# A change to a kernel

A Trainium2 kernel in raw Bass. Each change is traced through the code before it is run; then its result is given, and at the end why.

## The inputs

From the reference program:

~~~python
kernel_name = 'mk_prb_d1_jaxref_r4_b26716'
_drawn_inputs = setup_inputs
def setup_inputs(seed: int=0):
    np.random.seed(seed)
    _w = jnp.asarray
    def _L0_attn_setup():
        import jax, jax.numpy as jnp
        import numpy as np
        import math
        D_MODEL = 512
        NUM_HEADS = 16
        HEAD_DIM = D_MODEL // NUM_HEADS
        key = jax.random.key(seed)
        k_x, k_wqkv, k_bqkv, k_wo, k_bo = jax.random.split(key, 5)
        B, S = (2, 512)
        scale = 1.0 / math.sqrt(D_MODEL)
        return {'x': jax.random.normal(k_x, (B, S, D_MODEL), dtype=jnp.float32), 'w_qkv': jax.random.normal(k_wqkv, (3 * D_MODEL, D_MODEL), dtype=jnp.float32) * scale, 'b_qkv': jax.random.normal(k_bqkv, (3 * D_MODEL,), dtype=jnp.float32) * 0.01, 'w_out': jax.random.normal(k_wo, (D_MODEL, D_MODEL), dtype=jnp.float32) * scale, 'b_out': jax.random.normal(k_bo, (D_MODEL,), dtype=jnp.float32) * 0.01}
    _L0_attn_in = _L0_attn_setup()
    def _L0_ffn_setup():
        import jax, jax.numpy as jnp
        import numpy as np
        HIDDEN = 512
        INTER = 1408
        B, S = (2, 512)
        def _ternary(key, shape):
            return jax.random.randint(key, shape, -1, 2).astype(jnp.float32)
        key = jax.random.key(seed)
        ks = jax.random.split(key, 7)
        x = jax.random.normal(ks[0], (B, S, HIDDEN), dtype=jnp.float32)
        gate_w = _ternary(ks[1], (INTER, HIDDEN))
        up_w = _ternary(ks[2], (INTER, HIDDEN))
        down_w = _ternary(ks[3], (HIDDEN, INTER))
        gate_s = jax.random.uniform(ks[4], (INTER,), minval=0.01, maxval=0.1, dtype=jnp.float32)
        up_s = jax.random.uniform(ks[5], (INTER,), minval=0.01, maxval=0.1, dtype=jnp.float32)
        down_s = jax.random.uniform(ks[6], (HIDDEN,), minval=0.01, maxval=0.1, dtype=jnp.float32)
        return {'x': x, 'gate_w': gate_w, 'up_w': up_w, 'down_w': down_w, 'gate_s': gate_s, 'up_s': up_s, 'down_s': down_s}
    _L0_ffn_in = _L0_ffn_setup()
    _d = {'L0_attn_x': _L0_attn_in['x'], 'L0_attn_w_qkv': _L0_attn_in['w_qkv'], 'L0_attn_b_qkv': _L0_attn_in['b_qkv'], 'L0_attn_w_out': _L0_attn_in['w_out'], 'L0_attn_b_out': _L0_attn_in['b_out'], 'L0_ffn_gate_w': _L0_ffn_in['gate_w'], 'L0_ffn_up_w': _L0_ffn_in['up_w'], 'L0_ffn_down_w': _L0_ffn_in['down_w'], 'L0_ffn_gate_s': _L0_ffn_in['gate_s'], 'L0_ffn_up_s': _L0_ffn_in['up_s'], 'L0_ffn_down_s': _L0_ffn_in['down_s']}
    _x0 = _d['L0_attn_x']
    _d['L0_attn_x'] = jax.random.normal(jax.random.fold_in(jax.random.key(seed), 1), (16, 512, 512), dtype=_x0.dtype)
    del _x0
    return _d
def setup_inputs(seed=0):
    import zlib
    import numpy as np
    out = dict(_drawn_inputs(seed))
    spreads = {}
    factors = {'L0_attn_b_qkv': 8.0, 'L0_attn_b_out': 8.0}
    for name, (base, spread) in spreads.items():
        noise = np.random.default_rng([zlib.crc32(name.encode()), seed]).standard_normal(out[name].shape)
        drawn = base * np.exp(spread * noise) if base else spread * noise
        out[name] = jnp.asarray(drawn.astype(out[name].dtype))
    for name, factor in factors.items():
        out[name] = (out[name] * factor).astype(out[name].dtype)
    return out
~~~

## The kernel

This version passes the check below. Parts that the changes do not touch are left out, as marked.

~~~python
from contextlib import ExitStack
import concourse.bass as bass
from concourse import mybir
ACT = mybir.ActivationFunctionType
ALU = mybir.AluOpType
AX = mybir.AxisListType
F32 = mybir.dt.float32
F16 = mybir.dt.float16
I32 = mybir.dt.int32
D = 512
S = 512
NG = 4
HPG = 4
INTER = 1408
NI = INTER // 128
EPS = 1e-5
XS = 2.0 ** 11
WS = 2.0 ** 13
QS = 2.0 ** 4
PS = 2.0 ** 15
HS = 2.0 ** 4
MASK = -1.0e30
U = 10
NSB = 4
NHT = 14
NSTAT = 8
class Waits:
    def __init__(self, eng):
        self.eng = eng
        self.seen = {}
    def wait_ge(self, sem, value):
        if value > self.seen.get(sem.name, 0):
            self.eng.wait_ge(sem, value)
            self.seen[sem.name] = value
def fused_block(nc, x, w_qkv, b_qkv, w_out, b_out, gate, up, down, gate_s, up_s, down_s, out):
    B = x.shape[0]
    args = (B, x, w_qkv, b_qkv, w_out, b_out, gate, up, down, gate_s, up_s, down_s, out)
    with ExitStack() as ctx:
        flag = fast_path(nc, ctx, *args)
        general = nc.values_load(flag[0:1, 0:1], min_val=0, max_val=3)
    with nc.If(general > 0), ExitStack() as ctx:
        general_path(nc, ctx, *args)
    nc.end_ifs()
def segs(u):
    p, k = divmod(u, 5)
    if k < 2:
        return [(2 * p + k, 3, 0)]
    if k < 4:
        return [(2 * p + k - 2, 2, 0), (2 * p + k - 2, 0, 384)]
    return [(2 * p, 1, 0), (2 * p + 1, 1, 256)]
def fast_path(nc, ctx, B, x, w_qkv, b_qkv, w_out, b_out, gate, up, down, gate_s, up_s, down_s, out):
    sb = lambda name, shape, dt: ctx.enter_context(nc.sbuf_tensor(name, shape, dt))
    sem = lambda name: ctx.enter_context(nc.semaphore(name))
    NGRP = 4 * B
    NU = U * NGRP
    NF = 2 * NI * B
# ... lines 57 to 66 left out
    def carve(n):
        parts[0] += n
        return small[:, parts[0] - n:parts[0]]
    bq, gsh, cis, half, ones = (carve(n) for n in (12, NI, NI, 1, 1))
    st_m, st_s, st_r, most, fl = (carve(n) for n in (2 * NSTAT, 2 * NSTAT, 2 * NSTAT, 20, 5))
    lst = [carve(9) for _ in range(4)]
    tests = carve(6 * NI)
    miss, peak = tests[:, 0:3 * NI], tests[:, 3 * NI:6 * NI]
    flag, flag_i = fl[0:1, 0:4], fl[0:1, 4:5].bitcast(I32)
    flag_p = lst[0]
    xnT = [sb(f"xnT{i}", [128, 8, 512], F16) for i in range(2)]
    vv = sb("vv", [128, 2, 4, 512], F16)
    q32 = [sb(f"q32_{i}", [128, 512], F32) for i in range(2)]
    qkp = [sb(f"qkp{i}", [128, 4, 512], F16) for i in range(2)]
    stk = [sb(f"stk{i}", [96, 4, 2, 512], F16) for i in range(2)]
    phl = [[sb(f"phl{i}", [128, 2, 2, 128 * (i + 1)], F16)] for i in range(3)]
    phl.append([sb(f"phl3_{p}", [128, 2, 2, 512], F16) for p in range(2)])
    pt = [sb(f"pt{i}", [128, 52, 128], F16) for i in range(2)]
    ft = [sb(f"ft{i}", [128, 256], F32) for i in range(3)]
    fh = [sb(f"fh{i}", [128, 256], F32) for i in range(3)]
    ht = sb("ht", [128, NHT, 2, 256], F16)
    x0 = [ht[:, NHT - 8 + 2 * t:NHT - 6 + 2 * t].rearrange("p a b c -> p (a b c)").bitcast(F32) for t in range(4)]
    att = sb("att", [128, 2, 4, 512], F16)
    res = [sb(f"res{i}", [128, 512], F32) for i in range(4)]
    dtmp = q32[0]
    xin = [sb(f"xin{i}", [128, 512], F32) for i in range(2)]
    xhl = [sb(f"xhl{i}", [128, 2, 512], F16) for i in range(2)]
    bank = [ctx.enter_context(nc.psum_tensor(f"bank{i}", [128, 512], F32)) for i in range(8)]
    s_s, s_qk, s_v, s_av, s_o, s_gu, s_dn, s_oe, s_flag = (sem("s_" + n) for n in ("s", "qk", "v", "av", "o", "gu", "dn", "oe", "flag"))
    a_exp, a_rec, a_hi, a_q32, a_vh, a_a32, a_ft, a_up, a_xh, a_w, a_wo, a_ms = (sem("a_" + n) for n in ("exp", "rec", "hi", "q32", "vh", "a32", "ft", "up", "xh", "w", "wo", "ms"))
    v_max, v_rc, v_lo, v_fa, v_fh, v_vl, v_oy, v_dd = (sem("v_" + n) for n in ("max", "rc", "lo", "fa", "fh", "vl", "oy", "dd"))
    v_bn, v_bna, v_var, v_xs, v_xl, v_w, v_wo, v_peak, v_most, v_chk, v_end = (
        sem("v_" + n) for n in ("bn", "bna", "var", "xs", "xl", "w", "wo", "peak", "most", "chk", "end"))
    p_qh, p_ql, p_ah, p_al, p_fm, p_hh, p_fl, p_res, p_dy = (sem("p_" + n) for n in ("qh", "ql", "ah", "al", "fm", "hh", "fl", "res", "dy"))
    p_rs, p_xh, p_w, p_ne, p_zero, p_set = (sem("p_" + n) for n in ("rs", "xh", "w", "ne", "zero", "set"))
    d_small = [sem(f"d_small{i}") for i in range(5)]
    d_w = [sem(f"d_w{i}") for i in range(12)]
    d_ffn = [sem(f"d_ffn{i}") for i in range(15)]
    d_x0 = [sem(f"d_x0{i}") for i in range(4)]
    d_xin = [sem(f"d_xin{i}") for i in range(2)]
    d_xT = [sem(f"d_xT{i}") for i in range(4)]
    d_stk = [sem(f"d_stk{i}") for i in range(4)]
    d_pt = [[sem(f"d_pt{i}")] for i in range(3)] + [[sem(f"d_pt3_{p}") for p in range(2)]]
    d_res = [sem(f"d_res{i}") for i in range(4)]
    d_last = sem("d_last")
    d_y = [sem(f"d_y{i}") for i in range(4)]
    F_WIN = ((2, 2, 4, 5), (0, 2, 4, 5, 8), (0, 2, 4, 5, 7, 8), (0, 0, 2, 3, 4, 5, 8))
    F_FIRST = 1
# ... lines 115 to 123 left out
    AV_K, QK_K = 4, (3, 6)
# ... lines 125 to 163 left out
    LAST = NU + 6
    early_bank = [bank[i] for i in (4, 5, 0, 1)]
    job_bank, job_free, drained = {}, {}, []
    def job(name, drain, value):
        j = len(drained)
        job_bank[name] = bank[6 + j % 2]
        job_free[name] = drained[j - 2] if j > 1 else None
        drained.append((drain, value))
# ... lines 172 to 185 left out
            b, hf, tp = v_at[n]
            job(("v", b, hf, tp), v_vl, 4 * b + 2 * hf + tp + 1)
        if n in o_at:
            job(("o", *o_at[n]), v_oy, 4 * o_at[n][0] + o_at[n][1] + 1)
    pair = lambda t, i: t[:, 2 * i:2 * i + 2, :].rearrange("p a b -> p (a b)").bitcast(F32)
    stage = [res[i][:, :] for i in range(4)]
    stage += [pair(att[:, i // 2], i % 2) for i in range(4)]
    stage += [pair(xnT[1], i) for i in range(4)]
    zeros = pt[1][:, 0:4, :].rearrange("p a b -> p (a b)")
    part = lambda qt, j: phl[qt][j // 2 if qt == 3 else 0]
    flat = lambda w: w.rearrange("p a b -> p (a b)")
    chunks = (8, 9, 0, 4, 1, 5, 10, 11, 2, 6, 3, 7)
    NCH = len(chunks)
    ready = {("wqkv", m): (v_w, n + 1) for n, m in enumerate(chunks)}
    ffn_loads, ffn_sem = [], {}
    for lo, hi in ((0, 1), (1, 3), (3, 5), (5, 7), (7, 9), (9, 11)):
        ffn_loads += [("wg", lo, hi), ("wu", lo, hi)]
    ffn_loads += [("wd", 0, 4), ("wd", 4, 8), ("wd", 8, 11)]
    for i, (name, lo, hi) in enumerate(ffn_loads):
        for k in range(lo, hi):
            ready[name, k] = (d_ffn[i], 16)
    ffn_load_at = {1: (12,), 3: (13,), 5: (14,)}
    for k in range(4):
        ready["wout", k] = (v_wo, k + 1)
    def xn_waits(w, b, tiles=(0, 1, 2, 3)):
        for t in tiles:
            w.wait_ge(d_xT[t], 16 * (b + 1))
    def tensor_program(eng):
        w = Waits(eng)
        mm = lambda o, lhs, rhs, start, stop, **k: eng.matmul(o, lhs, rhs, start=start, stop=stop, skip_group_check=True, **k)
        def scores(n):
            G, u = divmod(n, U)
            st, bk = stk[G % 2], bank[n % NSB]
            w.wait_ge(d_stk[2 * (G % 2) + u // 5], 96 * (G // 2 + 1))
            w.wait_ge(v_lo, n - NSB + 1)
            for j, qt, off in segs(u):
                W = 128 * (qt + 1)
                i = mm(bk[:, off:off + W], st[:, j, 0, 128 * qt:128 * qt + 128], st[:, j, 1, 0:W], True, True)
            i.then_inc(s_s, 1)
        def job_bank_free(name):
            if job_free[name]:
                w.wait_ge(*job_free[name])
            return job_bank[name]
        def qk(G, c):
            b, g = divmod(G, 4)
            m, xt = g + 4 * c, xnT[b % 2]
            w.wait_ge(*ready["wqkv", m])
            xn_waits(w, b)
            bk = job_bank_free(("qk", G, c))
            for kt in range(4):
                for wp, xp in ((0, 0), (0, 1), (1, 0)):
                    i = mm(bk[:, :], wqkv[:, wp, m, kt], xt[:, 4 * xp + kt], kt == 0 and not wp and not xp, kt == 3 and wp == 1)
            i.then_inc(s_qk, 1)
        def v(b, hf, tp):
            xt = xnT[b % 2]
            w.wait_ge(*ready["wqkv", 8 + 2 * hf])
            w.wait_ge(*ready["wqkv", 9 + 2 * hf])
            xn_waits(w, b, (2 * tp, 2 * tp + 1))
            bk = job_bank_free(("v", b, hf, tp))
            for tl in range(2):
                for kt in range(4):
                    for wp, xp in ((0, 0), (1, 0), (0, 1)):
                        i = mm(bk[:, 256 * tl:256 * tl + 256], xt[:, 4 * xp + kt, 128 * (2 * tp + tl):128 * (2 * tp + tl) + 128],
                               wqkv[:, wp, 8 + 2 * hf:10 + 2 * hf, kt], kt == 0 and not wp and not xp, kt == 3 and xp == 1)
            i.then_inc(s_v, 1)
        def av(G):
            b, g = divmod(G, 4)
            for qt in range(3):
# ... lines 254 to 258 left out
            for kt in range(4):
                for k, (vp, pp) in enumerate(((0, 0), (1, 0), (0, 1))):
                    for j in range(4):
                        step = 12 + 2 * (j % 2) + pp
                        a = step * kt + 2 * (j % 2) + pp + kt
                        i = mm(bk[32 * j:32 * j + 32, 128 * kt:512], vv[:, vp, kt, 128 * g + 32 * j:128 * g + 32 * j + 32],
                               pt[j // 2][:, a:a + step * (3 - kt) + 1:step, :], kt == 0 and k == 0, kt == 3 and k == 2,
                               tile_position=(0, 32 * j))
            i.then_inc(s_av, 1)
        def out_products(bk, t, lo, hi):
            prods = [(kt, ap, wp) for kt in range(4) for ap, wp in ((0, 0), (0, 1), (1, 0))]
            for kt, ap, wp in prods[lo:hi]:
                i = mm(bk[:, :], att[:, ap, kt, 128 * t:128 * t + 128], wout[:, wp, kt], kt == 0 and not ap and not wp, kt == 3 and ap == 1)
            return i
        def o(b, t):
            for k in range(4):
                w.wait_ge(*ready["wout", k])
            w.wait_ge(p_al, 4 * b + 4)
            bk = job_bank_free(("o", b, t))
            out_products(bk, t, 0, 12).then_inc(s_o, 1)
        def gate_up(f):
            b, c = divmod(f, 2 * NI)
            hf, k = divmod(c, NI)
            xt, bk = xnT[b % 2], bank[4 + f % 2]
            w.wait_ge(*ready["wg", k])
            w.wait_ge(*ready["wu", k])
            xn_waits(w, b)
            if f >= 2 and f % 2 == 0:
                w.wait_ge(v_fh, f // 2)
            if f >= 2 and f % 2:
                w.wait_ge(v_fa, f - 1)
            for z, wt in enumerate((wg, wu)):
                for kt in range(4):
                    for xp in range(2):
                        i = mm(bk[:, 256 * z:256 * z + 256], wt[:, k, kt], xt[:, 4 * xp + kt, 256 * hf:256 * hf + 256],
                               kt == 0 and xp == 0, kt == 3 and xp == 1)
            i.then_inc(s_gu, 1)
        def down_product(b, t):
            f0 = 22 * b + 11 * (t // 2)
            for k in range(NI):
                w.wait_ge(*ready["wd", k])
            w.wait_ge(p_fl, f0 + NI)
            bk = job_bank_free(("d", b, t))
            for k in range(NI):
                for pp in range(2):
                    i = mm(bk[:, :], ht[:, (f0 + k) % NHT, pp, 128 * (t % 2):128 * (t % 2) + 128], wd[:, k],
                           k == 0 and pp == 0, k == NI - 1 and pp == 1)
            i.then_inc(s_dn, 1)
        def keep_busy(bk, count):
            for _ in range(count):
                mm(bk[:, :], zeros[:, 0:128], zeros[:, :], True, True)
        w.wait_ge(p_zero, 1)
        keep_busy(bank[0], 40)
        v(0, 0, 0)
        qk(0, 0)
        qk(0, 1)
        v(0, 0, 1)
        qk(1, 0)
        qk(1, 1)
        for f in range(F_FIRST):
            gate_up(f)
        keep_busy(bank[0], 11)
        for n in range(LAST):
            if n < NU:
                scores(n)
            if NU <= n < NU + 4:
                t = n - NU
                w.wait_ge(p_al, 4 * B - 1)
                w.wait_ge(v_fh, NF // 2)
                w.wait_ge(v_fa, NF)
                if t >= 2:
                    w.wait_ge(v_lo, NU - 5 + t)
                out_products(early_bank[t], t, 0, 9).then_inc(s_oe, 1)
            if n in d_at:
                down_product(*d_at[n])
# ... lines 334 to 341 left out
            for f in f_at.get(n, ()):
                gate_up(f)
        w.wait_ge(s_oe, 4)
        w.wait_ge(v_lo, NU)
        keep_busy(bank[2], 12)
        w.wait_ge(p_al, 4 * B)
        for t in range(4):
            out_products(early_bank[t], t, 9, 12).then_inc(s_o, 1)
        w.wait_ge(v_chk, 1)
        w.wait_ge(v_lo, NU)
        eng.matmul(bank[3][0:1, 0:3], ones[:, :], flag_p[:, 0:3], start=True, stop=True).then_inc(s_flag, 1)
    def scalar_program(eng):
        w = Waits(eng)
        def weight(n):
            w.wait_ge(d_w[n], 16)
            eng.activation(flat(wqkv[:, 0, chunks[n]]), stage[n], ACT.Copy, scale=WS).then_inc(a_w, 1)
        def wout_high(k):
            w.wait_ge(d_xin[k % 2], 16 * xin_turn["wout", k])
            eng.activation(wout[:, 0, k], xin[k % 2][:, :], ACT.Copy, scale=WS).then_inc(a_wo, 1)
        def count_misses(c):
            w.wait_ge(p_ne, c + 1)
            eng.activation(xin[c % 2][:, :], xin[c % 2][:, :], ACT.Abs, accum_out=miss[:, c:c + 1]).then_inc(a_ms, 1)
        def tanh(f):
            k = f % NI
            w.wait_ge(p_set, 7)
            if f >= 3:
                w.wait_ge(*((p_fm, (f - 1) // 2) if f % 2 == 0 else (v_fh, (f - 1) // 2)))
            w.wait_ge(s_gu, f + 1)
            eng.activation(ft[f % 3][:, :], bank[4 + f % 2][:, 0:256], ACT.Tanh, scale=gsh[:, k:k + 1]).then_inc(a_ft, 1)
            if f % 2:
                w.wait_ge(p_set, 8)
                w.wait_ge(p_fl, f - 2)
                eng.activation(fh[f % 3][:, :], bank[4 + f % 2][:, 256:512], ACT.Copy, scale=cis[:, k:k + 1]).then_inc(a_up, 1)
        def drain_qk(G, c):
            m = G % 4 + 4 * c
            w.wait_ge(p_set, 7)
            w.wait_ge(p_ql, 2 * G + c)
            w.wait_ge(s_qk, 2 * G + c + 1)
            eng.activation(q32[1][:, :], job_bank["qk", G, c][:, :], ACT.Identity, bias=bq[:, m:m + 1],
                           scale=QS / (XS * WS)).then_inc(a_q32, 1)
        def drain_av(G):
            g = G % 4
            w.wait_ge(p_al, G)
            w.wait_ge(p_dy, ds_ahead[G])
            w.wait_ge(s_av, G + 1)
            eng.activation(q32[0][:, :], job_bank["av", G][:, :], ACT.Identity, bias=bq[:, 8 + g:9 + g], scale=1.0 / PS).then_inc(a_a32, 1)
        def v_high(b, hf, tp):
            psum = job_bank["v", b, hf, tp][:, :].rearrange("p (a f) -> p a f", a=2)
            if b:
                w.wait_ge(s_av, 4 * (b - 1) + 2 * hf + 2)
            w.wait_ge(s_v, 4 * b + 2 * hf + tp + 1)
            eng.activation(vv[:, 0, 2 * tp:2 * tp + 2, 256 * hf:256 * hf + 256], psum, ACT.Copy, scale=QS / (XS * WS)).then_inc(a_vh, 1)
        def high(n):
            G, u = divmod(n, U)
            pb = bank[n % NSB]
            if n < 2:
                w.wait_ge(d_xT[2], 16)
                w.wait_ge(d_xT[3], 16)
            for j, qt, off in segs(u):
                w.wait_ge(*((d_pt[3][j // 2], 16 * G) if qt == 3 else (d_pt[qt][0], 16 * (2 * G + j // 2))))
            if n % 2 == 0:
                c0 = 2 * (n % NSTAT)
                w.wait_ge(v_rc, n // 2 + 1)
                eng.activation(st_r[:, c0:c0 + 4], st_r[:, c0:c0 + 4], ACT.Copy, scale=PS).then_inc(a_rec, 1)
            w.wait_ge(a_rec, n // 2 + 1)
            for k, (j, qt, off) in enumerate(segs(u)):
                c, W = 2 * (n % NSTAT) + k, 128 * (qt + 1)
                i = eng.activation(part(qt, j)[:, j % 2, 0], pb[:, off:off + W], ACT.Copy, scale=st_r[:, c:c + 1])
            i.then_inc(a_hi, 1)
        def exponent(n):
            pb = bank[n % NSB]
            w.wait_ge(v_max, n + 1)
            for k, (j, qt, off) in enumerate(segs(n % U)):
                c, W = 2 * (n % NSTAT) + k, 128 * (qt + 1)
                i = eng.activation(pb[:, off:off + W], pb[:, off:off + W], ACT.Exp, bias=st_m[:, c:c + 1], scale=-1.0,
                                   accum_out=st_s[:, c:c + 1])
            i.then_inc(a_exp, 1)
        for t in range(4):
            hl = xhl[t][:, 0] if t < 2 else phl[3][0][:, t - 2, 0]
            w.wait_ge(v_xs, t + 1)
            eng.activation(hl, x0[t], ACT.Copy).then_inc(a_xh, 1)
            weight(t)
        for n in range(4, 7):
            weight(n)
        v_high(0, 0, 0)
        weight(7)
        drain_qk(0, 0)
        weight(8)
        drain_qk(0, 1)
        weight(9)
        v_high(0, 0, 1)
        weight(10)
# ... lines 434 to 455 left out
    def vector_program(eng):
        w = Waits(eng)
        def weight_low(n):
            w.wait_ge(a_w, n + 1)
            m = chunks[n]
            eng.scalar_tensor_tensor(flat(wqkv[:, 1, m]), stage[n], WS, flat(wqkv[:, 0, m]), ALU.mult, ALU.subtract).then_inc(v_w, 1)
        def wout_low(k):
            w.wait_ge(a_wo, k + 1)
            eng.scalar_tensor_tensor(wout[:, 1, k], xin[k % 2][:, :], WS, wout[:, 0, k], ALU.mult, ALU.subtract).then_inc(v_wo, 1)
        def statistics(i, t, xi):
            st = lst[t]
            eng.bn_stats(st[:, 0:6], xi).then_inc(v_bn, 1)
            w.wait_ge(v_bn, i + 1)
            eng.bn_aggr(st[:, 6:8], st[:, 0:6]).then_inc(v_bna, 1)
            w.wait_ge(v_bna, i + 1)
            eng.tensor_scalar(st[:, 5:6], st[:, 7:8], EPS, 1.0 / (XS * XS), op0=ALU.add, op1=ALU.mult).then_inc(v_var, 1)
        def scaled(i, t, xi):
            st = lst[t]
            w.wait_ge(p_rs, i + 1)
            eng.tensor_scalar(xi, xi, st[:, 6:7], st[:, 8:9], op0=ALU.subtract, op1=ALU.mult).then_inc(v_xs, 1)
        def reciprocals(n):
            c0 = 2 * (n % NSTAT)
            if n == 0:
                w.wait_ge(p_set, 3)
            w.wait_ge(a_exp, n + 2)
            eng.reciprocal(st_r[:, c0:c0 + 4], st_s[:, c0:c0 + 4]).then_inc(v_rc, 1)
        def maximum(n):
            bk = bank[n % NSB]
            if n == 0:
                w.wait_ge(p_set, 2)
            w.wait_ge(s_s, n + 1)
            for k, (j, qt, off) in enumerate(segs(n % U)):
                c, W = 2 * (n % NSTAT) + k, 128 * (qt + 1)
                i = eng.tensor_tensor_reduce(
                    out=bk[:, off:off + W], in0=bk[:, off:off + W], in1=mask[:, 512 - W:512],
                    scale=-(32.0 ** -0.5) / (QS * QS), scalar=3.0e38, op0=ALU.add, op1=ALU.min, accum_out=st_m[:, c:c + 1])
            i.then_inc(v_max, 1)
        def low(n):
            pb = bank[n % NSB]
            w.wait_ge(a_hi, n + 1)
            for k, (j, qt, off) in enumerate(segs(n % U)):
                c, W = 2 * (n % NSTAT) + k, 128 * (qt + 1)
                i = eng.scalar_tensor_tensor(part(qt, j)[:, j % 2, 1], pb[:, off:off + W], st_r[:, c:c + 1], part(qt, j)[:, j % 2, 0],
                                             ALU.mult, ALU.subtract)
            i.then_inc(v_lo, 1)
        def hidden(f):
            k = f % NI
            tt, hh, bk = ft[f % 3], fh[f % 3], bank[4 + f % 2]
            w.wait_ge(a_ft, f + 1)
            if f % 2:
                w.wait_ge(a_up, f // 2 + 1)
            eng.scalar_tensor_tensor(tt[:, :], tt[:, :], 1.0, bk[:, 0:256], ALU.add, ALU.mult).then_inc(v_fa, 1)
            if f % 2 == 0:
                w.wait_ge(p_set, 8)
                w.wait_ge(p_fl, f - 2)
                w.wait_ge(v_fa, f + 1)
                eng.scalar_tensor_tensor(hh[:, :], bk[:, 256:512], cis[:, k:k + 1], tt[:, :], ALU.mult, ALU.mult).then_inc(v_fh, 1)
        def v_low(b, hf, tp):
            psum = job_bank["v", b, hf, tp][:, :].rearrange("p (a f) -> p a f", a=2)
            half_of = lambda p: vv[:, p, 2 * tp:2 * tp + 2, 256 * hf:256 * hf + 256]
            w.wait_ge(a_vh, 4 * b + 2 * hf + tp + 1)
            eng.scalar_tensor_tensor(half_of(1), psum, QS / (XS * WS), half_of(0), ALU.mult, ALU.subtract).then_inc(v_vl, 1)
        def out_add(b, t):
            bk = job_bank["o", b, t] if b < B - 1 else early_bank[t]
            w.wait_ge(p_dy, 4 * b + t + 1)
            w.wait_ge(s_o, 4 * b + t + 1)
            eng.scalar_tensor_tensor(res[t][:, :], bk[:, :], 1.0 / (QS * WS), res[t][:, :], ALU.mult, ALU.add).then_inc(v_oy, 1)
        def down_scale(b, t):
            w.wait_ge(p_set, 9)
            w.wait_ge(p_dy, 4 * b + t)
            w.wait_ge(p_al, avs_ahead[b, t])
            w.wait_ge(s_dn, 4 * b + t + 1)
            eng.tensor_tensor(dtmp[:, :], job_bank["d", b, t][:, :], dsc[:, :], ALU.mult).then_inc(v_dd, 1)
        def check_most(i):
            if i < 16:
                src = flat(wqkv[:, 0, i]) if i < 12 else wout[:, 0, i - 12]
                w.wait_ge(*ready[("wqkv", i) if i < 12 else ("wout", i - 12)])
            else:
                src = (bq[:, :], cis[:, :], dsc[:, :])[i - 16]
            eng.tensor_reduce(most[:, i:i + 1], src, AX.X, ALU.max, apply_absolute_value=True).then_inc(v_most, 1)
        def check_peak(c):
            name, k = ffn_names[c]
            w.wait_ge(*ready[name, k])
            src = {"wg": flat(wg[:, k]), "wu": flat(wu[:, k]), "wd": wd[:, k]}[name]
            eng.tensor_reduce(peak[:, c:c + 1], src, AX.X, ALU.max, apply_absolute_value=True).then_inc(v_peak, 1)
        def check_end():
            col = lambda a, b=None: most[:, a:(b or a + 1)]
            w.wait_ge(v_xs, 4 * B)
            w.wait_ge(v_most, 19)
            w.wait_ge(v_peak, 3 * NI)
            eng.tensor_reduce(flag_p[:, 1:2], col(8, 12), AX.X, ALU.max)
            eng.tensor_reduce(flag_p[:, 2:3], col(12, 16), AX.X, ALU.max).then_inc(v_end, 1)
            w.wait_ge(v_end, 1)
            eng.tensor_scalar(flag_p[:, 1:3], flag_p[:, 1:3], WS / 1024, None, op0=ALU.is_ge)
            w.wait_ge(a_ms, 3 * NI)
            eng.tensor_scalar(miss[:, :], miss[:, :], 0.0, None, op0=ALU.not_equal)
            eng.tensor_scalar(peak[:, :], peak[:, :], 1.0, None, op0=ALU.is_gt)
            eng.tensor_scalar(col(0, 16), col(0, 16), 4.0 * WS, None, op0=ALU.is_gt)
            eng.tensor_scalar(col(16), col(16), 1024 * QS, None, op0=ALU.is_gt)
            eng.tensor_scalar(col(17), col(17), 0.5 * 65504 / (XS * XS * D * D), None, op0=ALU.is_gt)
            eng.tensor_scalar(col(18), col(18), 1.0 / HS, None, op0=ALU.is_gt).then_inc(v_end, 1)
            w.wait_ge(v_end, 2)
            eng.tensor_reduce(col(19), col(0, 19), AX.X, ALU.add)
            eng.tensor_reduce(flag_p[:, 0:1], tests[:, :], AX.X, ALU.add).then_inc(v_end, 1)
            w.wait_ge(v_end, 3)
            eng.tensor_tensor(flag_p[:, 0:1], flag_p[:, 0:1], col(19), ALU.add).then_inc(v_chk, 1)
        def check_flag():
            w.wait_ge(s_flag, 1)
            eng.tensor_scalar(flag[:, 0:1], bank[3][0:1, 0:1], 0.5, None, op0=ALU.is_gt)
            eng.tensor_scalar(flag[:, 1:3], bank[3][0:1, 1:3], 0.5, None, op0=ALU.is_lt).then_inc(v_end, 1)
            w.wait_ge(v_end, 4)
            eng.tensor_reduce(flag[:, 3:4], flag[:, 0:3], AX.X, ALU.add).then_inc(v_end, 1)
            w.wait_ge(v_end, 5)
            eng.tensor_copy(flag_i[:, :], flag[:, 3:4]).then_inc(v_end, 1)
        def first_statistics(t):
            w.wait_ge(d_x0[t], 16)
            statistics(t, t, x0[t])
        def first_scaled(t):
            w.wait_ge(p_rs, t + 1)
            eng.tensor_scalar(x0[t], x0[t], lst[t][:, 6:7], lst[t][:, 8:9], op0=ALU.subtract, op1=ALU.mult).then_inc(v_xs, 1)
        def first_low(t):
            hl = xhl[t][:, :, :] if t < 2 else phl[3][0][:, t - 2]
            w.wait_ge(a_xh, t + 1)
            eng.tensor_tensor(hl[:, 1], x0[t], hl[:, 0], ALU.subtract).then_inc(v_xl, 1)
        first_statistics(0)
        first_statistics(1)
        first_scaled(0)
        first_statistics(2)
        first_scaled(1)
        first_low(0)
        first_statistics(3)
        first_scaled(2)
        first_low(1)
        first_scaled(3)
        weight_low(0)
        first_low(2)
        weight_low(1)
        first_low(3)
        for n in range(2, 7):
            weight_low(n)
        v_low(0, 0, 0)
        for n in range(7, 10):
            weight_low(n)
        v_low(0, 0, 1)
        for n in range(10, 12):
            weight_low(n)
        for f in range(F_FIRST):
            hidden(f)
        for n in range(LAST):
# ... lines 605 to 617 left out
                out_add(*o_at[n - 1])
            if n in norm_at:
                b, t = norm_at[n]
                w.wait_ge(d_xin[t % 2], 16 * xin_turn["norm", b, t])
                statistics(4 * b + t, t, xin[t % 2][:, :])
            if n - 4 in norm_at:
                b, t = norm_at[n - 4]
                hl = xhl[t % 2]
                w.wait_ge(p_xh, 4 * b + t - 3)
                w.wait_ge(v_xs, 4 * b + t + 1)
                eng.tensor_tensor(hl[:, 1], xin[t % 2][:, :], hl[:, 0], ALU.subtract).then_inc(v_xl, 1)
            if n - 2 in norm_at:
                b, t = norm_at[n - 2]
                scaled(4 * b + t, t, xin[t % 2][:, :])
            if n - 1 in wout_at:
                wout_low(wout_at[n - 1])
            if n in peak_at:
                check_peak(peak_at[n])
            if 0 <= n - 40 * (B - 1) < 19:
# ... lines 637 to 642 left out
    def gpsimd_program(eng):
        w = Waits(eng)
        def load_ffn(i):
            name, lo, hi = ffn_loads[i]
            if name == "wd":
                dst = wd[:, lo:hi]
            else:
                dst = {"wg": wg, "wu": wu}[name][:, lo:hi].rearrange("p k a b -> p k (a b)")
            eng.dma_start(dst, {"wg": gate, "wu": up, "wd": down}[name][lo:hi].rearrange("k p f -> p k f")).then_inc(d_ffn[i], 16)
        def compare(c):
            name, k = ffn_names[c]
            w16 = {"wg": flat(wg[:, k]), "wu": flat(wu[:, k]), "wd": wd[:, k]}[name]
            w.wait_ge(*ready[name, k])
            w.wait_ge(d_xin[c % 2], 16 * xin_turn["check", c])
            eng.tensor_tensor(xin[c % 2][:, :], xin[c % 2][:, :], w16, ALU.subtract).then_inc(p_ne, 1)
        def split_qk(G, c):
            kp, s = qkp[G % 2], q32[1]
            hi, lo = ((1, 0), (2, 3))[c]
            i = 2 * G + c + 1
            for p in range(2):
                w.wait_ge(d_stk[2 * (G % 2) + p], 96 * (G // 2))
            w.wait_ge(a_q32, i)
            eng.tensor_scalar(kp[:, hi], s[:, :], 1.0, 1.0, op0=ALU.mult, op1=ALU.mult).then_inc(p_qh, 1)
            w.wait_ge(p_qh, i)
            eng.tensor_tensor(kp[:, lo], s[:, :], kp[:, hi], ALU.subtract).then_inc(p_ql, 1)
        def split_av(G):
            b, g = divmod(G, 4)
            w.wait_ge(s_o, 4 * b)
            if G == 0:
                w.wait_ge(v_w, 8)
            w.wait_ge(a_a32, G + 1)
            eng.tensor_scalar(att[:, 0, g], q32[0][:, :], 1.0, 1.0, op0=ALU.mult, op1=ALU.mult).then_inc(p_ah, 1)
            w.wait_ge(p_ah, G + 1)
            eng.tensor_tensor(att[:, 1, g], q32[0][:, :], att[:, 0, g], ALU.subtract).then_inc(p_al, 1)
        def split_hidden(f):
# ... lines 678 to 680 left out
            elif f >= NHT - 8:
                w.wait_ge(v_xl, 4)
            if f % 2:
                w.wait_ge(a_up, f // 2 + 1)
                w.wait_ge(v_fa, f + 1)
                eng.tensor_tensor(hh[:, :], hh[:, :], ft[f % 3][:, :], ALU.mult).then_inc(p_fm, 1)
                w.wait_ge(p_fm, f // 2 + 1)
            else:
                w.wait_ge(v_fh, f // 2 + 1)
            eng.tensor_scalar(hs[:, 0], hh[:, :], 1.0, 1.0, op0=ALU.mult, op1=ALU.mult).then_inc(p_hh, 1)
            w.wait_ge(p_hh, f + 1)
            eng.tensor_tensor(hs[:, 1], hh[:, :], hs[:, 0], ALU.subtract).then_inc(p_fl, 1)
        def residual(b, t):
            w.wait_ge(d_small[4], 16)
            w.wait_ge(d_res[t], 16 * (b + 1))
            eng.tensor_tensor(res[t][:, :], res[t][:, :], bout[:, :], ALU.add).then_inc(p_res, 1)
        def down_add(b, t):
            w.wait_ge(p_res, 4 * b + t + 1)
            w.wait_ge(v_dd, 4 * b + t + 1)
            eng.tensor_tensor(res[t][:, :], res[t][:, :], dtmp[:, :], ALU.add).then_inc(p_dy, 1)
        def root(i, t):
            st = lst[t]
            w.wait_ge(v_var, i + 1)
            eng.tensor_tensor(st[:, 8:9], st[:, 5:6], half[:, :], ALU.pow).then_inc(p_rs, 1)
        def load_xin(what):
            i = what[-1] % 2
            if xin_free[what]:
                w.wait_ge(*xin_free[what])
            if what[0] == "norm":
                src = x[what[1], 128 * what[2]:128 * what[2] + 128, :]
            elif what[0] == "wout":
                src = w_out[what[1]]
            else:
                name, k = ffn_names[what[1]]
                src = {"wg": gate, "wu": up, "wd": down}[name][k]
            eng.dma_start(xin[i][:, :], src).then_inc(d_xin[i], 16)
        def store_y(b, t):
            w.wait_ge(v_oy, 4 * b + t + 1)
            eng.dma_start(out[b, 128 * t:128 * t + 128, :], res[t][:, :]).then_inc(d_y[t], 16)
        def load_res(b, t):
            if b:
                w.wait_ge(d_y[t], 16 * b)
            else:
                w.wait_ge(v_w, t + 1)
            eng.dma_start(res[t][:, :], x[b, 128 * t:128 * t + 128, :]).then_inc(d_res[t], 16)
        eng.memset(zeros[:, :], 0.0).then_inc(p_zero, 1)
        eng.memset(mask[:, :], 0.0).then_inc(p_set, 1)
        eng.memset(ones[:, :], 1.0)
        w.wait_ge(p_set, 1)
        eng.affine_select(out=mask[:, 384:512], in_=mask[:, 384:512], compare_op=ALU.is_ge, fill=MASK, base=0,
                          pattern=[[-1, 128]], channel_multiplier=1).then_inc(p_set, 1)
        eng.memset(st_s[:, :], 1.0)
        eng.memset(half[:, :], -0.5).then_inc(p_set, 1)
        w.wait_ge(p_set, 3)
        for t in range(4):
            root(t, t)
        w.wait_ge(d_small[0], 16)
        eng.tensor_scalar(bq[:, :], bq[:, :], QS, 1.0, op0=ALU.mult, op1=ALU.mult).then_inc(p_set, 1)
        w.wait_ge(d_small[1], 16)
        w.wait_ge(d_small[2], 16)
        eng.tensor_tensor(cis[:, :], gsh[:, :], cis[:, :], ALU.mult).then_inc(p_set, 1)
        w.wait_ge(p_set, 5)
        eng.tensor_scalar(gsh[:, :], gsh[:, :], 0.5 / XS, 1.0, op0=ALU.mult, op1=ALU.mult).then_inc(p_set, 2)
        eng.tensor_scalar(cis[:, :], cis[:, :], 0.5 * HS / (XS * XS), 1.0, op0=ALU.mult, op1=ALU.mult).then_inc(p_set, 1)
        w.wait_ge(d_xT[3], 16)
        for i in range(6):
            load_ffn(i)
        split_qk(0, 0)
        split_qk(0, 1)
        load_ffn(6)
        load_ffn(7)
        split_qk(1, 0)
        split_qk(1, 1)
        for i in range(8, 12):
            load_ffn(i)
        w.wait_ge(d_small[3], 16)
        eng.tensor_scalar(dsc[:, :], dsc[:, :], 1.0 / HS, 1.0, op0=ALU.mult, op1=ALU.mult).then_inc(p_set, 1)
        load_xin(xin_load_at[-1])
        for f in range(F_FIRST):
            split_hidden(f)
        for n in range(LAST):
# ... lines 762 to 771 left out
                down_add(*d_at[n - 1])
            for f in f_at.get(n - 1, ()):
                split_hidden(f)
            if n in check_at:
                compare(check_at[n])
            if n - 3 in norm_at:
                b, t = norm_at[n - 3]
                i = 4 * b + t
                if t >= 2:
                    w.wait_ge(d_xT[t - 2], 16 * (b + 1))
                elif b >= 2:
                    w.wait_ge(d_xT[t + 2], 16 * b)
                else:
                    w.wait_ge(d_xT[t], 16)
                w.wait_ge(v_xs, i + 1)
                eng.tensor_scalar(xhl[t % 2][:, 0], xin[t % 2][:, :], 1.0, 1.0, op0=ALU.mult, op1=ALU.mult).then_inc(p_xh, 1)
            for i in ffn_load_at.get(n, ()):
                load_ffn(i)
            if n in xin_load_at:
                load_xin(xin_load_at[n])
            if n - 2 in o_at:
                store_y(*o_at[n - 2])
            if n in res_at:
                load_res(*res_at[n])
    def sync_program(eng):
        w = Waits(eng)
        def load_weight(n):
            eng.dma_start(stage[n], w_qkv[chunks[n]]).then_inc(d_w[n], 16)
        def turn_x(b, t, hl):
            w.wait_ge(v_xl, 4 * b + t + 1)
            if b == 1:
                w.wait_ge(v_w, NCH)
            if b >= 2:
                w.wait_ge(s_gu, 22 * (b - 1))
                w.wait_ge(s_v, 4 * (b - 1))
                w.wait_ge(s_qk, 8 * (b - 1))
            eng.dma_start_transpose(xnT[b % 2][:, :, 128 * t:128 * t + 128], flat(hl)).then_inc(d_xT[t], 16)
        def stack(G, p, blks):
            w.wait_ge(s_s, U * (G - 2) + 5 * p + 5)
            w.wait_ge(p_ql, 2 * G + 2)
            for blk in blks:
                a, step = ((1, 1), (1, 2), (0, 2))[blk]
                for j in (2 * p, 2 * p + 1):
                    eng.dma_start(stk[G % 2][32 * blk:32 * blk + 32, j],
                                  qkp[G % 2][32 * j:32 * j + 32, a:a + step + 1:step, :]).then_inc(d_stk[2 * (G % 2) + p], 16)
        def turn_p(G, p, qt, n):
            nb = 4 * (qt + 1)
            w.wait_ge(s_av, G)
            w.wait_ge(v_lo, n + 1)
            eng.dma_start_transpose(pt[p][:, 12 * qt:12 * qt + nb, :],
                                    part(qt, 2 * p)[:, :, :, :].rearrange("p a b c -> p (a b c)")).then_inc(d_pt[qt][p if qt == 3 else 0], 16)
        for t in range(4):
            eng.dma_start(x0[t], x[0, 128 * t:128 * t + 128, :]).then_inc(d_x0[t], 16)
        for n in range(3):
            load_weight(n)
        for i, (dst, src) in enumerate(((bq[:, :], b_qkv), (gsh, gate_s), (cis, up_s))):
            eng.dma_start(dst, src).then_inc(d_small[i], 16)
        load_weight(3)
        for t in range(4):
            turn_x(0, t, xhl[t] if t < 2 else phl[3][0][:, t - 2])
            load_weight(4 + t)
        for i, (dst, src) in enumerate(((dsc, down_s), (bout, b_out))):
            eng.dma_start(dst[:, :], src.to_broadcast([128, 512])).then_inc(d_small[i + 3], 16)
        for n in range(8, NCH):
            load_weight(n)
        stack(0, 0, (0, 1, 2))
        stack(0, 1, (0, 1, 2))
        for n in range(LAST):
            G, k = divmod(n, U)
            if k == 1 and G:
                turn_p(G - 1, 1, 2, n - 3)
                turn_p(G - 1, 1, 0, n - 3)
            if k == 2 and G:
                turn_p(G - 1, 1, 1, n - 3)
# ... lines 846 to 875 left out
def general_path(nc, ctx, B, x, w_qkv, b_qkv, w_out, b_out, gate, up, down, gate_s, up_s, down_s, out):
    sb = lambda name, shape, dt=F32: ctx.enter_context(nc.sbuf_tensor("g_" + name, shape, dt))
    pe, dve, act, pool, sp = nc.tensor, nc.vector, nc.scalar, nc.gpsimd, nc.sync
    loads = ctx.enter_context(nc.semaphore("g_loads"))
    xt = sb("x", [128, 4, 512])
    xn = sb("xn", [128, 4, 512])
    xnT = sb("xnT", [128, 4, 512])
# ... lines 883 to 887 left out
    wo = sb("wo", [128, 4, 512])
# ... lines 889 to 904 left out
    ps = [ctx.enter_context(nc.psum_tensor(f"g_ps{i}", [128, 512], F32)) for i in range(8)]
    loaded = [0]
    def load(dst, src):
        sp.dma_start(dst, src).then_inc(loads, 16)
        loaded[0] += 16
    def step():
        if loaded[0]:
            sp.wait_ge(loads, loaded[0])
            loaded[0] = 0
            nc.all_engine_barrier()
            sp.sem_clear(loads)
        nc.all_engine_barrier()
    def product(o, pairs):
        for n, (w, m) in enumerate(pairs):
            pe.matmul(o, w, m, start=n == 0, stop=n == len(pairs) - 1)
# ... lines 920 to 930 left out
    pool.affine_select(out=ident[:, :], in_=ident[:, :], compare_op=ALU.not_equal, fill=1.0, base=0,
                       pattern=[[-1, 128]], channel_multiplier=1)
    pool.affine_select(out=head[:, :], in_=head[:, :], compare_op=ALU.is_ge, fill=0.0, base=0,
                       pattern=[[-32, 4]], channel_multiplier=1)
    dve.tensor_scalar(gh[:, :], gs[:, :], 0.5, None, op0=ALU.mult)
    step()
    pool.affine_select(out=head[:, :], in_=head[:, :], compare_op=ALU.is_ge, fill=0.0, base=31,
                       pattern=[[32, 4]], channel_multiplier=-1)
# ... lines 939 to 1048 left out
_INS = ["L0_attn_x", "L0_attn_w_qkv", "L0_attn_b_qkv", "L0_attn_w_out", "L0_attn_b_out", "L0_ffn_gate_w",
        "L0_ffn_up_w", "L0_ffn_down_w", "L0_ffn_gate_s", "L0_ffn_up_s", "L0_ffn_down_s"]
def kernel(**inputs):
# ... lines 1052 to 1065 left out
        "up": tiles(a["L0_ffn_up_w"]),
# ... lines 1067 to 1073 left out
    for name, v in laid.items():
        v = _np.ascontiguousarray(v)
        arrays[f"in_{name}_dram"] = v
        args.append(nc.dram_tensor(f"in_{name}_dram", v.shape, _mybir.dt.from_np(v.dtype), kind="ExternalInput").ap())
    args.append(nc.dram_tensor("out_0_dram", a["L0_attn_x"].shape, _mybir.dt.from_np(_np.dtype("float32")), kind="ExternalOutput").ap())
# ... lines 1079 to 1082 left out
~~~

## The check

Each version is built for the chip and then run in the instruction-level simulator with its race detector on. The run must end, and the outputs must be finite and agree with the reference within bounds. A version can fail by a data race, a semaphore race, a deadlock, NaN or inf, wrong values, a read of memory that it has not written, or a refusal by the build. The simulator fills memory that was never written with NaN and refuses most reads of bytes that still belong to an earlier tile.

## Change 1, to the kernel above

~~~diff
--- before.py
+++ after.py
@@ -92,13 +92,13 @@
     xin = [sb(f"xin{i}", [128, 512], F32) for i in range(2)]
     xhl = [sb(f"xhl{i}", [128, 2, 512], F16) for i in range(2)]
     bank = [ctx.enter_context(nc.psum_tensor(f"bank{i}", [128, 512], F32)) for i in range(8)]
-    s_s, s_qk, s_v, s_av, s_o, s_gu, s_dn, s_oe, s_flag = (sem("s_" + n) for n in ("s", "qk", "v", "av", "o", "gu", "dn", "oe", "flag"))
-    a_exp, a_rec, a_hi, a_q32, a_vh, a_a32, a_ft, a_up, a_xh, a_w, a_wo, a_ms = (sem("a_" + n) for n in ("exp", "rec", "hi", "q32", "vh", "a32", "ft", "up", "xh", "w", "wo", "ms"))
+    s_s, s_qk, s_v, s_av, s_o, s_gu, s_dn, s_oe, s_xt, s_flag = (sem("s_" + n) for n in ("s", "qk", "v", "av", "o", "gu", "dn", "oe", "xt", "flag"))
+    a_exp, a_rec, a_hi, a_q32, a_vh, a_a32, a_ft, a_up, a_xh, a_xt, a_w, a_wo, a_ms = (sem("a_" + n) for n in ("exp", "rec", "hi", "q32", "vh", "a32", "ft", "up", "xh", "xt", "w", "wo", "ms"))
     v_max, v_rc, v_lo, v_fa, v_fh, v_vl, v_oy, v_dd = (sem("v_" + n) for n in ("max", "rc", "lo", "fa", "fh", "vl", "oy", "dd"))
-    v_bn, v_bna, v_var, v_xs, v_xl, v_w, v_wo, v_peak, v_most, v_chk, v_end = (
-        sem("v_" + n) for n in ("bn", "bna", "var", "xs", "xl", "w", "wo", "peak", "most", "chk", "end"))
+    v_bn, v_bna, v_var, v_xs, v_xl, v_xt, v_w, v_wo, v_peak, v_most, v_chk, v_end = (
+        sem("v_" + n) for n in ("bn", "bna", "var", "xs", "xl", "xt", "w", "wo", "peak", "most", "chk", "end"))
     p_qh, p_ql, p_ah, p_al, p_fm, p_hh, p_fl, p_res, p_dy = (sem("p_" + n) for n in ("qh", "ql", "ah", "al", "fm", "hh", "fl", "res", "dy"))
-    p_rs, p_xh, p_w, p_ne, p_zero, p_set = (sem("p_" + n) for n in ("rs", "xh", "w", "ne", "zero", "set"))
+    p_rs, p_x0, p_xh, p_w, p_ne, p_zero, p_unit, p_set = (sem("p_" + n) for n in ("rs", "x0", "xh", "w", "ne", "zero", "unit", "set"))
     d_small = [sem(f"d_small{i}") for i in range(5)]
     d_w = [sem(f"d_w{i}") for i in range(12)]
     d_ffn = [sem(f"d_ffn{i}") for i in range(15)]
@@ -192,6 +192,9 @@
     stage += [pair(att[:, i // 2], i % 2) for i in range(4)]
     stage += [pair(xnT[1], i) for i in range(4)]
     zeros = pt[1][:, 0:4, :].rearrange("p a b -> p (a b)")
+    unit = pt[1][:, 4, :]
+    first_hl = [xhl[0], xhl[1], phl[3][0][:, 0], phl[3][0][:, 1]]
+    first_bank = [(bank[t], bank[4 + t % 2]) for t in range(4)]
     part = lambda qt, j: phl[qt][j // 2 if qt == 3 else 0]
     flat = lambda w: w.rearrange("p a b -> p (a b)")
     chunks = (8, 9, 0, 4, 1, 5, 10, 11, 2, 6, 3, 7)
@@ -209,7 +212,11 @@
         ready["wout", k] = (v_wo, k + 1)
     def xn_waits(w, b, tiles=(0, 1, 2, 3)):
         for t in tiles:
-            w.wait_ge(d_xT[t], 16 * (b + 1))
+            if b:
+                w.wait_ge(d_xT[t], 16 * b)
+            else:
+                w.wait_ge(a_xt, t + 1)
+                w.wait_ge(v_xt, t + 1)
     def tensor_program(eng):
         w = Waits(eng)
         mm = lambda o, lhs, rhs, start, stop, **k: eng.matmul(o, lhs, rhs, start=start, stop=stop, skip_group_check=True, **k)
@@ -307,8 +314,22 @@
         def keep_busy(bk, count):
             for _ in range(count):
                 mm(bk[:, :], zeros[:, 0:128], zeros[:, :], True, True)
+        def first_transposes(t):
+            hl = first_hl[t]
+            for p, made in enumerate(((a_xh, t + 1), (v_xl, t + 1))):
+                w.wait_ge(*made)
+                if p and t >= 2:
+                    w.wait_ge(v_xt, t - 1)
+                bk = first_bank[t][p]
+                for kt in range(4):
+                    i = mm(bk[:, 128 * kt:128 * kt + 128], hl[:, p, 128 * kt:128 * kt + 128], unit, True, True)
+                i.then_inc(s_xt, 1)
         w.wait_ge(p_zero, 1)
-        keep_busy(bank[0], 40)
+        keep_busy(bank[7], 10)
+        w.wait_ge(p_unit, 1)
+        for t in range(4):
+            first_transposes(t)
+            keep_busy(bank[7], (4, 4, 3, 0)[t])
         v(0, 0, 0)
         qk(0, 0)
         qk(0, 1)
@@ -317,7 +338,6 @@
         qk(1, 1)
         for f in range(F_FIRST):
             gate_up(f)
-        keep_busy(bank[0], 11)
         for n in range(LAST):
             if n < NU:
                 scores(n)
@@ -395,8 +415,7 @@
             G, u = divmod(n, U)
             pb = bank[n % NSB]
             if n < 2:
-                w.wait_ge(d_xT[2], 16)
-                w.wait_ge(d_xT[3], 16)
+                w.wait_ge(s_xt, 8)
             for j, qt, off in segs(u):
                 w.wait_ge(*((d_pt[3][j // 2], 16 * G) if qt == 3 else (d_pt[qt][0], 16 * (2 * G + j // 2))))
             if n % 2 == 0:
@@ -416,12 +435,24 @@
                 i = eng.activation(pb[:, off:off + W], pb[:, off:off + W], ACT.Exp, bias=st_m[:, c:c + 1], scale=-1.0,
                                    accum_out=st_s[:, c:c + 1])
             i.then_inc(a_exp, 1)
-        for t in range(4):
-            hl = xhl[t][:, 0] if t < 2 else phl[3][0][:, t - 2, 0]
-            w.wait_ge(v_xs, t + 1)
-            eng.activation(hl, x0[t], ACT.Copy).then_inc(a_xh, 1)
-            weight(t)
-        for n in range(4, 7):
+        def first_high(t):
+            w.wait_ge(p_x0, t + 1)
+            eng.activation(first_hl[t][:, 0], x0[t], ACT.Copy).then_inc(a_xh, 1)
+        def first_moved(t):
+            w.wait_ge(s_xt, 2 * t + 1)
+            eng.activation(xnT[0][:, 0:4, 128 * t:128 * t + 128], first_bank[t][0][:, :].rearrange("p (a b) -> p a b", a=4), ACT.Copy).then_inc(a_xt, 1)
+        first_high(0)
+        weight(0)
+        first_high(1)
+        first_moved(0)
+        weight(1)
+        first_high(2)
+        first_moved(1)
+        first_high(3)
+        first_moved(2)
+        weight(2)
+        first_moved(3)
+        for n in range(3, 7):
             weight(n)
         v_high(0, 0, 0)
         weight(7)
@@ -540,7 +571,7 @@
             eng.tensor_reduce(peak[:, c:c + 1], src, AX.X, ALU.max, apply_absolute_value=True).then_inc(v_peak, 1)
         def check_end():
             col = lambda a, b=None: most[:, a:(b or a + 1)]
-            w.wait_ge(v_xs, 4 * B)
+            w.wait_ge(v_xs, 4 * (B - 1))
             w.wait_ge(v_most, 19)
             w.wait_ge(v_peak, 3 * NI)
             eng.tensor_reduce(flag_p[:, 1:2], col(8, 12), AX.X, ALU.max)
@@ -570,28 +601,29 @@
         def first_statistics(t):
             w.wait_ge(d_x0[t], 16)
             statistics(t, t, x0[t])
-        def first_scaled(t):
-            w.wait_ge(p_rs, t + 1)
-            eng.tensor_scalar(x0[t], x0[t], lst[t][:, 6:7], lst[t][:, 8:9], op0=ALU.subtract, op1=ALU.mult).then_inc(v_xs, 1)
         def first_low(t):
-            hl = xhl[t][:, :, :] if t < 2 else phl[3][0][:, t - 2]
+            hl = first_hl[t]
             w.wait_ge(a_xh, t + 1)
             eng.tensor_tensor(hl[:, 1], x0[t], hl[:, 0], ALU.subtract).then_inc(v_xl, 1)
+        def first_low_moved(t):
+            w.wait_ge(s_xt, 2 * t + 2)
+            eng.tensor_copy(xnT[0][:, 4:8, 128 * t:128 * t + 128], first_bank[t][1][:, :].rearrange("p (a b) -> p a b", a=4)).then_inc(v_xt, 1)
         first_statistics(0)
         first_statistics(1)
-        first_scaled(0)
         first_statistics(2)
-        first_scaled(1)
         first_low(0)
         first_statistics(3)
-        first_scaled(2)
         first_low(1)
-        first_scaled(3)
+        first_low_moved(0)
         weight_low(0)
         first_low(2)
+        first_low_moved(1)
         weight_low(1)
         first_low(3)
-        for n in range(2, 7):
+        first_low_moved(2)
+        weight_low(2)
+        first_low_moved(3)
+        for n in range(3, 7):
             weight_low(n)
         v_low(0, 0, 0)
         for n in range(7, 10):
@@ -624,7 +656,7 @@
                 b, t = norm_at[n - 4]
                 hl = xhl[t % 2]
                 w.wait_ge(p_xh, 4 * b + t - 3)
-                w.wait_ge(v_xs, 4 * b + t + 1)
+                w.wait_ge(v_xs, 4 * b + t - 3)
                 eng.tensor_tensor(hl[:, 1], xin[t % 2][:, :], hl[:, 0], ALU.subtract).then_inc(v_xl, 1)
             if n - 2 in norm_at:
                 b, t = norm_at[n - 2]
@@ -723,8 +755,11 @@
             else:
                 w.wait_ge(v_w, t + 1)
             eng.dma_start(res[t][:, :], x[b, 128 * t:128 * t + 128, :]).then_inc(d_res[t], 16)
-        eng.memset(zeros[:, :], 0.0).then_inc(p_zero, 1)
+        eng.memset(pt[1][:, 0:5, :], 0.0).then_inc(p_zero, 1)
         eng.memset(mask[:, :], 0.0).then_inc(p_set, 1)
+        w.wait_ge(p_zero, 1)
+        eng.affine_select(out=unit, in_=unit, compare_op=ALU.not_equal, fill=1.0, base=0,
+                          pattern=[[-1, 128]], channel_multiplier=1).then_inc(p_unit, 1)
         eng.memset(ones[:, :], 1.0)
         w.wait_ge(p_set, 1)
         eng.affine_select(out=mask[:, 384:512], in_=mask[:, 384:512], compare_op=ALU.is_ge, fill=MASK, base=0,
@@ -734,6 +769,8 @@
         w.wait_ge(p_set, 3)
         for t in range(4):
             root(t, t)
+            w.wait_ge(p_rs, t + 1)
+            eng.tensor_scalar(x0[t], x0[t], lst[t][:, 6:7], lst[t][:, 8:9], op0=ALU.subtract, op1=ALU.mult).then_inc(p_x0, 1)
         w.wait_ge(d_small[0], 16)
         eng.tensor_scalar(bq[:, :], bq[:, :], QS, 1.0, op0=ALU.mult, op1=ALU.mult).then_inc(p_set, 1)
         w.wait_ge(d_small[1], 16)
@@ -742,7 +779,6 @@
         w.wait_ge(p_set, 5)
         eng.tensor_scalar(gsh[:, :], gsh[:, :], 0.5 / XS, 1.0, op0=ALU.mult, op1=ALU.mult).then_inc(p_set, 2)
         eng.tensor_scalar(cis[:, :], cis[:, :], 0.5 * HS / (XS * XS), 1.0, op0=ALU.mult, op1=ALU.mult).then_inc(p_set, 1)
-        w.wait_ge(d_xT[3], 16)
         for i in range(6):
             load_ffn(i)
         split_qk(0, 0)
@@ -778,11 +814,11 @@
                 b, t = norm_at[n - 3]
                 i = 4 * b + t
                 if t >= 2:
-                    w.wait_ge(d_xT[t - 2], 16 * (b + 1))
+                    w.wait_ge(d_xT[t - 2], 16 * b)
                 elif b >= 2:
-                    w.wait_ge(d_xT[t + 2], 16 * b)
+                    w.wait_ge(d_xT[t + 2], 16 * (b - 1))
                 else:
-                    w.wait_ge(d_xT[t], 16)
+                    w.wait_ge(s_xt, 2 * t + 2)
                 w.wait_ge(v_xs, i + 1)
                 eng.tensor_scalar(xhl[t % 2][:, 0], xin[t % 2][:, :], 1.0, 1.0, op0=ALU.mult, op1=ALU.mult).then_inc(p_xh, 1)
             for i in ffn_load_at.get(n, ()):
@@ -827,13 +863,10 @@
         for i, (dst, src) in enumerate(((bq[:, :], b_qkv), (gsh, gate_s), (cis, up_s))):
             eng.dma_start(dst, src).then_inc(d_small[i], 16)
         load_weight(3)
-        for t in range(4):
-            turn_x(0, t, xhl[t] if t < 2 else phl[3][0][:, t - 2])
-            load_weight(4 + t)
+        for n in range(4, NCH):
+            load_weight(n)
         for i, (dst, src) in enumerate(((dsc, down_s), (bout, b_out))):
             eng.dma_start(dst[:, :], src.to_broadcast([128, 512])).then_inc(d_small[i + 3], 16)
-        for n in range(8, NCH):
-            load_weight(n)
         stack(0, 0, (0, 1, 2))
         stack(0, 1, (0, 1, 2))
         for n in range(LAST):
~~~

### Trace

1. The diff, in order.
- Semaphores `s_xt`, `a_xt`, `v_xt`, `p_x0`, `p_unit` are added.
- `unit = pt[1][:, 4, :]`, `first_hl` and `first_bank` (banks 0-3 for high parts, 4/5 alternating for low parts) are added.
- `xn_waits`: batch 0 waits on `a_xt`/`v_xt`; batch b waits `d_xT[t] >= 16 * b`.
- PE: `first_transposes` is added; `keep_busy` moves to bank 7 and its later call goes.
- Scalar: `high` waits `s_xt >= 8`; `first_high` writes `first_hl[t][:, 0]` and `first_moved` writes `xnT[0][:, 0:4]`.
- Vector: `check_end` waits `v_xs >= 4 * (B - 1)`; `first_scaled` is removed; `first_low_moved` is added; the `norm_at[n - 4]` wait becomes `4 * b + t - 3`.
- Pool: wider memset, `affine_select` on `unit`, scaling of `x0`, one `d_xT[3]` wait removed, and the `xhl` reuse waits renumbered.
- Sync: `turn_x(0, ...)` is removed and weight loads are reordered.

2. New operands. `unit` is a [128,128] F16 SBUF slice. `first_transposes` gives `hl[:, p, 128*kt:...]` as stationary and `unit` as moving, writing 128 F32 columns of a bank; four of them fill 512 columns, exactly 2 KiB. This is an ordinary matmul by identity, so F32 output is right. The Pool instructions added touch only SBUF. The two evacuations read PSUM on ScalarE and VectorE and write F16 to SBUF, which both may do.

3. Is `unit` written before it is read? The memset of `pt[1][:, 0:5, :]` raises `p_zero`, Pool waits for it, `affine_select` raises `p_unit`, and PE runs `w.wait_ge(p_unit, 1)` before the loop. The early `keep_busy` reads blocks 0-3 while `affine_select` writes block 4: disjoint bytes. Later `turn_p` writes `pt[1]` only after `v_lo`, which follows scores that PE completes after the transposes. Closed.

4. Ordering of `x0`. `statistics` raises `v_var` after waiting for `v_bna`, itself after `v_bn`. Pool `root` waits `v_var`, Pool waits `p_rs >= t + 1`, then scales in place and raises `p_x0`. ScalarE waits `p_x0 >= t + 1`. VectorE `first_low` waits `a_xh >= t + 1`, which comes after that. Reads and the write are chained.

5. PSUM in the prologue. For t=0 the banks are 0 and 4; t=1: 1 and 5; t=2: 2 and 4; t=3: 3 and 5. The third use of the low pair needs bank 4 drained: `if p and t >= 2: w.wait_ge(v_xt, t - 1)` gives `v_xt >= 1` at t=2 and 2 at t=3. `s_xt` is 2t+1 after the high part and 2t+2 after the low part, matching `first_moved` and `first_low_moved`. PE's later `keep_busy` writes bank 7, not a bank being read. Scores on bank 0 and `gate_up(0)` on bank 4 come behind `qk`, which calls `xn_waits` for all four tiles, thus `a_xt >= 4` and `v_xt >= 4`.

6. Could the prologue stall? ScalarE runs high 0, weight 0, high 1, moved 0. Moved 0 needs `s_xt >= 1`, which needs `a_xh >= 1` and `p_unit`. VectorE's `first_low(0)` needs only `a_xh >= 1`, and `first_low_moved(0)` needs `s_xt >= 2`, reached after `v_xl >= 1`. For t=2 the low transpose needs `v_xt >= 1`, and VectorE issues `first_low_moved(0)` before `first_low(2)`. Weight 0 and its low half do not depend on the transposes. No cycle there.

7. The renumbered `d_xT`. `turn_x(0)` is gone, so the first increment of `d_xT[t]` is batch 1 and its value after batch b is 16b. `xn_waits` uses 16b. The Pool guards for xhl: b=1, t=0 waits `s_xt >= 2`; b=1, t=2 waits `d_xT[0] >= 16`; b=2, t=0 waits `d_xT[2] >= 16`. Each names the previous user of that `xhl` buffer. `phl[3][0]` is protected by `s_xt >= 8` in `high`. `v_xl` still gets four increments from `first_low`, so `turn_x`'s `4 * b + t + 1` holds.

8. The same treatment for `v_xs`. Its removed increments are the four in `first_scaled`. The remaining one is in `scaled`, called for `norm_at` entries. The entry (b, t) therefore brings `v_xs` to 4(b-1)+t+1 = 4b+t-3. `check_end` was lowered to `4 * (B - 1)` = 60, and the VectorE low wait to `4 * b + t - 3`. Which other line waits on `v_xs`?

9. The Pool branch for `norm_at[n - 3]` has `i = 4 * b + t` and, as unchanged context, `w.wait_ge(v_xs, i + 1)`. For b=1, t=0 it waits for 5, while `scaled` for that tile leaves `v_xs` at 1. A middle tile, b=8, t=1, asks 34 and its own `scaled` gives 30. The last, b=15, t=3, asks 64 with a total of 60. The offset is four at every tile.

10. Could later `scaled` calls supply the missing four? If (1,0) sits at n0, VectorE runs its `scaled` at n0+2. At n0+4 VectorE waits `p_xh >= 4*1+0-3` = 1, and this line precedes the `scaled` call of the same iteration. Before it, only the calls at n0+2 and n0+3 can have run, so `v_xs` is at most 2. The increment of `p_xh` is on the Pool instruction behind the wait for 5. Pool waits for VectorE and VectorE waits for Pool. Even without that cycle, the last tile's 64 exceeds 60, so no spacing of `norm_at` can save it.

11. Is the branch certain to run? The table `norm_at` is built in lines left out, but B is 16, batches after 0 get their activations through `xhl` in this path, and the branch's cases `b >= 2` and its `else` cover b=1. `fast_path` runs before the flag is loaded, so `general_path` is no escape.

12. Remaining places. Removing Pool's `d_xT[3]` wait ahead of `load_ffn` is forced, since that semaphore now gets no prologue increment. The declarations of `wg`/`wu` are left out, so any overlap cannot be read here. Parts of `scalar_program`, `split_hidden` and `sync_program` are also left out, along with the slot tables in `kernel`'s companions; nothing printed there adds `v_xs` increments.

13. Weighing. The prologue's new transposes close on their waits. The stale `w.wait_ge(v_xs, i + 1)` is certain on every schedule and first bites at batch 1's first norm tile, where Pool and VectorE should block each other and the others follow. A hang is forecast.

Verdict before the run: it deadlocks (chance of passing: 3 in 100).

### Result

The version deadlocked.

~~~text
DeadlockException: Deadlock detected!
simulate(): machine quiescent with 45 timeline(s) still parked — deadlock:
  core 0 I-17211: parked on SemWait { wait: SyncWait { sync_type: semaphore, id: 154, ant_name: Some("p_xh"), wait_mode: sem_ge_imm, wait_value: Some(1), wait_reg: None }, receive_overhead_ns: 11 }
  core 0 I-23880: parked on SemWait { wait: SyncWait { sync_type: semaphore, id: 123, ant_name: Some("v_max"), wait_mode: sem_ge_imm, wait_value: Some(8), wait_reg: None }, receive_overhead_ns: 8 }
  core 0 I-30273: parked on SemWait { wait: SyncWait { sync_type: semaphore, id: 134, ant_name: Some("v_xs"), wait_mode: sem_ge_imm, wait_value: Some(5), wait_reg: None }, receive_overhead_ns: 35 }
  core 0 I-34301: parked on SemWait { wait: SyncWait { sync_type: semaphore, id: 135, ant_name: Some("v_xl"), wait_mode: sem_ge_imm, wait_value: Some(5), wait_reg: None }, receive_overhead_ns: 0 }
  core 0 I-439: parked on SemWait { wait: SyncWait { sync_type: semaphore, id: 125, ant_name: Some("v_lo"), wait_mode: sem_ge_imm, wait_value: Some(6), wait_reg: None }, receive_overhead_ns: 29 }
[cut]
~~~

## Trying a fix

Steps 9 and 10 found this: the `v_xs` wait for 5 is Pool's unchanged `w.wait_ge(v_xs, i + 1)` at tile (1, 0), and the `p_xh` wait for 1 is VectorE's. The repair must count `scaled` alone, hence `i - 3`. No other printed `v_xs` wait is stale; the message is cut.

~~~diff
--- before.py
+++ after.py
@@ -820,5 +820,5 @@
                 else:
                     w.wait_ge(s_xt, 2 * t + 2)
-                w.wait_ge(v_xs, i + 1)
+                w.wait_ge(v_xs, i - 3)
                 eng.tensor_scalar(xhl[t % 2][:, 0], xin[t % 2][:, :], 1.0, 1.0, op0=ALU.mult, op1=ALU.mult).then_inc(p_xh, 1)
             for i in ffn_load_at.get(n, ()):
~~~

For tile (b, t), `i - 3` equals 4(b - 1) + t + 1, the value that its own `scaled` gives, so Pool still reads a scaled `xin` and then raises `p_xh`. The last tile asks 60 of 60. The risk is a fault that the hang hid: a race over memory of `wg` or `wu` after the removed `d_xT[3]` wait, or a stale count in a left-out line. The printed buffer reuse closes, so a pass is likely. Chance of passing: 88 in 100.

The patched version passed the check.

The run confirms that `i - 3` ends the hang and that no further fault shows in the simulator; it was not run on a chip. The patch cures the fault: Pool's copy still waits for its own tile's scaling, and nothing of the change or its overlap is given up. The feared reuse of `wg` or `wu` memory was a guess at left-out lines, and the run reported no race there. No other printed place needs mending.

## Why change 1 failed

A threshold on a counting semaphore must be high enough that the awaited work is done once it is reached, and no higher than the remaining producers can bring the count without the work behind the wait. The rule comes from the code's arithmetic. A chip would hang too: the Trainium skill's page on debugging hangs lists unsatisfiable semaphore waits as a cause (not run). Before the change, `first_scaled` supplied four increments, which made `i + 1` the right count.

The trace in hindsight. The forecast was right. Steps 8 to 10 decided it, and the run bears them out. One phrase in step 6 is false: "Weight 0 and its low half do not depend on the transposes". On VectorE, `weight_low(0)` is issued behind `first_low_moved(0)`, which waits for `s_xt` 2; there is still no cycle. Step 11 inferred the contents of `norm_at` from left-out lines; the message confirms that the branch is reached. The patched version leaves the new prologue unchanged, so its simulator run found no fault in it.

To carry over. When a change removes increments of a counting semaphore, list every wait on that name, including those in unchanged context lines on other engines, and recompute each threshold against the increments that remain.
